# A change to a kernel

A Trainium2 kernel in raw Bass. Each change is traced through the code before it is run; then its result is given, and at the end why.

## The inputs

From the reference program:

~~~python
kernel_name = 'mk_xattn_seq_d4_seqx_r4_843a72'
~~~

The reference program's inputs, by name, type and shape:

~~~text
x: float32 [8, 112, 512]
ctx_2048: float32 [8, 375, 512]
mask_Bx1xSxS2_ff0: float32 [8, 1, 112, 375]
mask_BxS2_bf1: bool [8, 375]
L0_xattn_Wq: float32 [512, 512]
L0_xattn_bq: float32 [512]
L0_xattn_Wk: float32 [512, 128]
L0_xattn_bk: float32 [128]
L0_xattn_Wv: float32 [512, 128]
L0_xattn_bv: float32 [128]
L0_xattn_Wo: float32 [512, 512]
L0_xattn_bo: float32 [512]
L0_xattn_gamma: float32 [512]
L0_xattn_beta: float32 [512]
L1_xattn_Wq: float32 [512, 512]
L1_xattn_bq: float32 [512]
L1_xattn_Wk: float32 [512, 128]
L1_xattn_bk: float32 [128]
L1_xattn_Wv: float32 [512, 128]
L1_xattn_bv: float32 [128]
L1_xattn_Wo: float32 [512, 512]
L1_xattn_bo: float32 [512]
L1_xattn_gamma: float32 [512]
L1_xattn_beta: float32 [512]
L2_xattn_Wq: float32 [512, 512]
L2_xattn_Wk: float32 [512, 512]
L2_xattn_Wv: float32 [512, 512]
L2_xattn_Wo: float32 [512, 512]
L2_xattn_ln_gamma: float32 [512]
L2_xattn_ln_beta: float32 [512]
L2_xattn_gate: float32 [1]
L3_xattn_ln1_scale: float32 [512]
L3_xattn_ln1_offset: float32 [512]
L3_xattn_wq1: float32 [512, 2048]
L3_xattn_bq1: float32 [2048]
L3_xattn_wk1: float32 [512, 2048]
L3_xattn_bk1: float32 [2048]
L3_xattn_wv1: float32 [512, 2048]
L3_xattn_bv1: float32 [2048]
L3_xattn_wo1: float32 [2048, 512]
L3_xattn_bo1: float32 [512]
L3_xattn_bias_k1: float32 [1, 1, 16, 128]
L3_xattn_bias_v1: float32 [1, 1, 16, 128]
L3_xattn_ln2_scale: float32 [512]
L3_xattn_ln2_offset: float32 [512]
L3_xattn_wq2: float32 [512, 2048]
L3_xattn_bq2: float32 [2048]
L3_xattn_wk2: float32 [512, 2048]
L3_xattn_bk2: float32 [2048]
L3_xattn_wv2: float32 [512, 2048]
L3_xattn_bv2: float32 [2048]
L3_xattn_wo2: float32 [2048, 512]
L3_xattn_bo2: float32 [512]
L3_xattn_bias_k2: float32 [1, 1, 16, 128]
L3_xattn_bias_v2: float32 [1, 1, 16, 128]
L3_xattn_ln_mlp_scale: float32 [512]
L3_xattn_ln_mlp_offset: float32 [512]
L3_xattn_w_fc1: float32 [512, 2048]
L3_xattn_b_fc1: float32 [2048]
L3_xattn_w_fc2: float32 [2048, 512]
L3_xattn_b_fc2: float32 [512]
~~~

## The kernel

This version passes the check below. Parts that the changes do not touch are left out, as marked.

~~~python
from contextlib import ExitStack
import concourse.bass as bass
from concourse import mybir
F32 = mybir.dt.float32
F32R = mybir.dt.float32r
U8 = mybir.dt.uint8
ALU = mybir.AluOpType
ACT = mybir.ActivationFunctionType
AX = mybir.AxisListType
P = 128
B, L, D, S = 8, 112, 512, 375
DC = D // P
# ... lines 13 to 17 left out
class Layer:
    def __init__(self, name, groups, qt, kt, vw, dh, heads, keys, scale, links, masked=False):
        self.name, self.groups, self.qt, self.kt, self.vw, self.dh = name, groups, qt, kt, vw, dh
        self.heads, self.keys, self.scale, self.masked = heads, keys, scale, masked
        self.gqa, self.last = name in ("L0", "L1"), name.startswith("L3")
        self.quads = len(heads) // 4
        self.chunks = [(0, P), (P, P), (2 * P, keys - 2 * P)]
        self.wq_parts = 8 if self.gqa else 1
        self.per = dict(
            q_ready=qt // 4, k_ready=kt, v_ready=3, s_ready=len(heads), pt_ready=3 * self.quads,
# ... lines 28 to 30 left out
            ctx_split=2, ctx_landed=16, link=links)
# ... lines 32 to 45 left out
    before = sum(ly.per[name] * ly.groups * B for ly in LAYERS[:i]) + (name not in NO_START)
    return step * LAYERS[i].per[name] + (before + count)
def weights_at(i, group, count):
    before = sum((6 + ly.wq_parts) * ly.groups for ly in LAYERS[:i]) + 1
# ... lines 50 to 52 left out
def build(nc, a, out):
# ... lines 54 to 56 left out
    with ExitStack() as ctx:
        X = ctx.enter_context(nc.sbuf_tensor("X", [L, B, D], F32))
        ident = ctx.enter_context(nc.sbuf_tensor("ident", [P, P], F32))
        minus_half = ctx.enter_context(nc.sbuf_tensor("minus_half", [P, 3], F32))
        prepare_context(nc, a, scratch_ctx, scratch_norm, scratch_w, X, ident, minus_half)
        for ly in (Small("L0", True, 0.25), Small("L1", True, 0.25), Small("L2", False, 32 ** -0.5)):
# ... lines 63 to 65 left out
def prepare_context(nc, a, scratch_ctx, scratch_norm, scratch_w, X, ident, minus_half):
    with ExitStack() as ctx:
        def sb(name, shape, dt=F32):
            return ctx.enter_context(nc.sbuf_tensor(name, shape, dt))
        def sem(name):
            return ctx.enter_context(nc.semaphore(name))
        nat = sb("nat", [P, 2, 3, D])
        normed = sb("normed", [P, 3, D])
        ctx_t = sb("ctx_t", [P, DC, KEYS])
        norm_t = sb("norm_t", [P, DC, KEYS])
        gamma = sb("ctx_gamma", [P, D])
        beta = sb("ctx_beta", [P, D])
        stats = sb("ctx_stats", [P, 3, 6])
# ... lines 79 to 82 left out
        bank = [ctx.enter_context(nc.psum_tensor(f"ctx_bank{i}", [P, 512], F32)) for i in range(8)]
        nat_landed = [sem(f"nat{half}_landed") for half in range(2)]
        vectors_landed, w_landed = sem("ctx_vectors_landed"), sem("w_landed")
        var_ready, rstd_ready = sem("ctx_var_ready"), sem("ctx_rstd_ready")
        cleared, ident_made, link = sem("cleared"), sem("ident_made"), sem("ctx_link")
# ... lines 88 to 91 left out
        settled = sem("head_settled")
        def settle(eng):
            eng.sem_inc(settled, 1)
# ... lines 95 to 145 left out
        def _(vec):
# ... lines 147 to 151 left out
            with vec.Fori(0, B // 2) as pair:
                for half in range(2):
# ... lines 154 to 173 left out
                    vec.tensor_tensor(normed[:], normed[:], gamma[:].unsqueeze(1).broadcast_to([P, 3, D]), ALU.mult)\
                       .then_inc(link, 1)
                    vec.wait_ge(link, LINKS * b + 10)
# ... lines 177 to 179 left out
                    for c in range(DC):
                        vec.wait_ge(norm_turned, 4 * b + c + 1)
                        vec.tensor_copy(norm_t[:, c, 0:S], bank[4 + c][:, 0:S]).then_inc(norm_copied, 1)
        @block.scalar
        def _(act):
            act.sem_inc(ctx_copied, 1)
            act.wait_ge(cleared, 3)
            with act.Fori(0, B) as b:
                act.wait_ge(ctx_stored, 16 * b + 16)
                for c in range(DC):
                    act.wait_ge(ctx_turned, 4 * b + c + 1)
                    act.activation(ctx_t[:, c, 0:S], bank[c][:, 0:S], ACT.Copy).then_inc(ctx_copied, 1)
            for n in range(16):
                act.wait_ge(w_turned, n + 1)
                act.activation(w_t[:, n // 4, n % 4, :], bank[n % 8][:, :], ACT.Copy).then_inc(w_copied, 1)
# ... lines 195 to 228 left out
def norm_rows(vec, chain, stats, x, y, eps, var_ready, rstd_ready, value, settle):
    chain(vec.bn_stats(stats[:, 0:6], x), settle)
    chain(vec.bn_aggr(stats[:, 6:8], stats[:, 0:6]))
    vec.tensor_scalar(stats[:, 8:9], stats[:, 7:8], eps, None, ALU.add).then_inc(var_ready, 1)
    vec.wait_ge(rstd_ready, value)
    chain(vec.tensor_scalar(y, x, stats[:, 6:7], stats[:, 8:9], ALU.subtract, ALU.mult))
class Small:
    def __init__(self, name, gqa, scale):
        self.name, self.gqa, self.scale = name, gqa, scale
        self.heads = 32 if gqa else 16
        self.quads = self.heads // 4
        self.qt = 8 if gqa else 4
# ... lines 241 to 250 stand in the diff
        self.key_after = [slot[self.qt + 3 * t + 2] // 3 for t in range(self.kt)]
        q, s = self.qt // 4, self.quads
        self.per = dict(
            q_ready=q, k_ready=self.kt, v_ready=3, s_ready=self.heads, pt_ready=3 * s, o_ready=s,
            inv_turned=1, spread=self.halves, out_ready=1,
# ... lines 256 to 270 stand in the diff
    def query(self, q, j):
        return (q // 2, 4 * (q % 2) + j) if self.gqa else (j, q)
    def key(self, q, j):
        return (q // 2, 0) if self.gqa else (j, q)
def load_small(nc, a, ly, scratch_w, X, ident, w, h_t, sems):
    with ExitStack() as ctx:
        def sb(name, shape, dt=F32):
            return ctx.enter_context(nc.sbuf_tensor(f"{ly.name}_{name}", shape, dt))
        def sem(name):
            sems.append(nc.alloc_semaphore(f"{ly.name}_{name}"))
            return sems[-1]
# ... lines 282 to 284 left out
        bank = [ctx.enter_context(nc.psum_tensor(f"{ly.name}_turn{i}", [P, 512], F32)) for i in range(4)]
        landed = {n: sem(f"{n}_landed") for n in "qkvo"}
        h_made, h_turned, h_copied = sem("h_made"), sem("h_turned"), sem("h_copied")
        w_high, w_cleared, sel_made = sem("w_high"), sem("w_cleared"), sem("sel_made")
        w_low, v_landed, sel_cleared = sem("w_low"), sem("vectors_landed"), sem("sel_cleared")
        pre = ly.name + "_xattn_"
        gqa = ly.gqa
# ... lines 292 to 326 left out
        def _(pool):
# ... lines 328 to 333 left out
            pool.wait_ge(sel_made, ly.halves)
# ... lines 335 to 355 left out
        def _(vec):
# ... lines 357 to 375 left out
            for n, raw in enumerate((stage["k"], stage["v"], stage_o)):
                vec.wait_ge(w_high, n + 1)
                name = "kvo"[n]
                vec.tensor_tensor(w[f"w{name}_l"][:], raw[:], w[f"w{name}_h"][:], ALU.subtract).then_inc(w_low, 1)
            if gqa:
                vec.wait_ge(v_landed, 16 * 13)
                vec.tensor_scalar(w["bq"][:], w["bq"][:], ly.scale, None, ALU.mult).then_inc(w_low, 1)
# ... lines 383 to 394 left out
def small_attention(nc, a, ly, scratch, scratch_w, X, ident, minus_half):
    sems = []
    with ExitStack() as ctx:
        def sb(name, shape, dt=F32):
            return ctx.enter_context(nc.sbuf_tensor(f"{ly.name}_{name}", shape, dt))
# ... lines 400 to 405 left out
            w |= {n: sb(n, [L, D]) for n in ("bo", "gamma", "beta")}
        else:
            w |= dict(gate=sb("gate", [L, 1]), tanh_gate=sb("tanh_gate", [L, 1]))
        load_small(nc, a, ly, scratch_w, X, ident, w, h_t, sems)
        small_steps(nc, a, ly, scratch, X, ident, minus_half, w, h_t, sems)
    nc.clear_and_free_semaphores(sems)
    nc.all_engine_barrier()
def small_steps(nc, a, ly, scratch, X, ident, minus_half, w, h_t, sems):
    gqa, quads, heads, at = ly.gqa, ly.quads, ly.heads, ly.at
    with ExitStack() as ctx:
        def sb(name, shape, dt=F32):
            return ctx.enter_context(nc.sbuf_tensor(f"{ly.name}_{name}", shape, dt))
        def psum(name):
            return ctx.enter_context(nc.psum_tensor(f"{ly.name}_{name}", [P, 512], F32))
        def sem(name):
            sems.append(nc.alloc_semaphore(f"{ly.name}_{name}"))
            return sems[-1]
# ... lines 423 to 437 left out
        o = sb("o", [P, ly.halves, 4 * L])
        o_h, o_l = (sb(n, [P, ly.halves, 4 * L], F32R) for n in ("o_h", "o_l"))
        y = sb("y", [L, D]) if gqa else None
        neg_max, row_sum, inv_sum = (sb(n, [L, heads]) for n in ("neg_max", "row_sum", "inv_sum"))
        inv_t = sb("inv_t", [heads, L])
        stats = sb("stats", [L, 9])
        A = [psum(f"A{i}") for i in range(2)]
        Sb = [psum(f"S{i}") for i in range(2)]
# ... lines 446 to 466 stand in the diff
        FIRST = [(name, k) for name, _, k in ahead + values_ahead]
        block = ctx.enter_context(nc.Block())
        @block.sync
        def _(sp):
            for name in ly.BY["sp"]:
                sp.sem_inc(s[name], 1)
            def load_context(n):
                wait(sp, "ctx_split", n, 0)
                settle(sp)
                sp.dma_start(ctx_raw[:].rearrange("p c k -> p (c k)"), scratch[n]).then_inc(s["ctx_landed"], 16)
            def load_mask(n):
                if gqa:
                    wait(sp, "max_ready", n, 0)
                    settle(sp)
                    sp.dma_start(mask[:], a["mask_Bx1xSxS2_ff0"][n, 0]).then_inc(s["mask_landed"], 16)
                else:
                    wait(sp, "mask_made", n, 0)
                    settle(sp)
                    sp.dma_start(mask_u8[:], a["mask_BxS2_bf1"][bass.ds(n, 1), :].broadcast_to([L, S]))\
                      .then_inc(s["mask_landed"], 16)
            def stack(n, name, low, hi, lo, dst, order):
                wait(sp, low, n, ly.per[low])
# ... lines 489 to 501 left out
            with sp.Fori(0, B - 1) as n:
                load_context(n + 1)
                load_mask(n + 1)
                stack(n + 1, "k_stacked", "k_lo", k_h, k_l, k_s, "hlh")
                stack(n + 1, "q_stacked", "q_lo", q_h, q_l, q_s, "hhl")
        @block.gpsimd
        def _(pool):
            for name in ly.BY["pool"]:
                pool.sem_inc(s[name], 1)
            def split_context(n):
                wait(pool, "ctx_landed", n, 16)
                if not isinstance(n, int) or n > 0:
                    wait(pool, "v_ready", n, 0)
                settle(pool)
# ... lines 516 to 534 stand in the diff
                act.sem_inc(s[name], 1)
            def project(n, bank, quad=None):
                for k in range(ly.qt // 4):
                    if quad not in (None, ly.query_after[k]):
                        continue
                    wait(act, "q_ready", n, k + 1)
                    if k == 0:
                        wait(act, "q_stacked", n, 0)
                    for t in range(4 * k, 4 * k + 4):
                        src = bank("q_lo", k + 1)[:, (t - 4 * k) * L:(t - 4 * k + 1) * L]
                        if gqa:
                            last = act.activation(q_h[:, t, :], src, ACT.Identity, bias=w["bq"][:, t:t + 1])
                        else:
                            last = act.activation(q_h[:, t, :], src, ACT.Copy)
                    last.then_inc(s["q_hi"], 1)
                for t in range(ly.kt):
# ... lines 551 to 553 left out
                    if t == 0:
                        wait(act, "k_stacked", n, 0)
                    src = bank("k_lo", t + 1)[:, 0:KEYS]
                    if gqa:
                        last = act.activation(k_h[:, t, :], src, ACT.Identity, bias=w["bk"][:])
# ... lines 559 to 574 stand in the diff
                    c = 4 * q + j
                    wait(act, "max_ready", n, c + 1)
                    p = probs[:, q % 2, j, :]
                    act.activation(p, p, ACT.Exp, bias=neg_max[:, c:c + 1], scale=-1.0,
                                   accum_out=row_sum[:, c:c + 1]).then_inc(s["exp_done"], 1)
                def turned(q, c):
                    rows = ROWS[c]
                    wait(act, "pt_ready", n, 3 * q + c + 1)
                    if q >= 2 and c == 0:
                        wait(act, "o_ready", n, q - 1)
                    act.activation(pt_h[0:rows, q % 2, c, :], T[(3 * q + c) % 2][0:rows, 0:4 * L], ACT.Copy)\
                       .then_inc(s["pt_hi"], 1)
                for j in range(4):
                    exp(0, j)
                for q in range(quads):
                    turned(q, 0)
                    exp(q + 1, 0)
                    turned(q, 1)
                    exp(q + 1, 1)
                    exp(q + 1, 2)
                    turned(q, 2)
                    exp(q + 1, 3)
# ... lines 597 to 608 stand in the diff
            all_steps(act, step)
        @block.tensor
        def _(pe):
            def product(out, pairs):
                terms = [(l, r) for (lh, ll), (rh, rl) in pairs for l, r in ((ll, rh), (lh, rl), (lh, rh))]
                for k, (l, r) in enumerate(terms):
                    last = pe.matmul(out, l, r, start=k == 0, stop=k == len(terms) - 1)
                return last
            def queries(n, k, j, to):
                t = 4 * k + j
                for c in range(DC):
                    last = pe.matmul(to[:, j * L:(j + 1) * L], w["wq"][:, c, t * P:(t + 1) * P], h_t[:, n, c, :],
                                     start=c == 0, stop=c == DC - 1)
                if j == 3:
                    last.then_inc(s["q_ready"], 1)
            def keys(n, t, part, to):
                if t == 0 and part == 0:
                    wait(pe, "ctx_split", n, 2)
# ... lines 627 to 633 left out
            def values(n, t, to):
                rows = ROWS[t]
                product(to[0:rows, 0:ly.vw],
                        [((ctx_h[:, c, t * P:t * P + rows], ctx_l[:, c, t * P:t * P + rows]),
                          (w["wv_h"][:, c, :], w["wv_l"][:, c, :])) for c in range(DC)]).then_inc(s["v_ready"], 1)
            for i, (name, k) in enumerate(FIRST):
                if i >= 2:
                    wait(pe, *(FIRST[i - 2][0], 0, FIRST[i - 2][1]))
                if name == "q_lo":
                    for j in range(4):
                        queries(0, k - 1, j, A[i % 2])
                elif name == "k_lo":
                    for part in range(3):
# ... lines 647 to 664 stand in the diff
                        return
                    h = 4 * q + j
                    if h == 0:
                        wait(pe, "k_stacked", n, ly.per["k_stacked"])
                        wait(pe, "q_stacked", n, ly.per["q_stacked"])
# ... lines 670 to 682 left out
                def weigh(q):
                    wait(pe, "pt_lo", n, 3 * q + 3)
                    wait(pe, "o_copied", n, max(q - 1, 0))
                    if q == 0:
                        wait(pe, "v_taken", n, 3)
                    to = O[q % 2]
# ... lines 689 to 692 left out
                    else:
                        for j in range(4):
                            col = slice(32 * (4 * q + j), 32 * (4 * q + j) + 32)
                            last = product(to[0:32, j * L:(j + 1) * L],
# ... lines 697 to 701 left out
                def fill(slot):
                    for kind, k, part in ly.fill[slot] if more else ():
                        use = ("q_lo" if kind == "q" else "k_lo", 1, k + 1)
                        to = bank(use) if part == 0 else bank_of(use, more)
# ... lines 706 to 711 stand in the diff
                    turn(q, 0)
                    fill(3 * q)
                    turn(q, 1)
# ... lines 715 to 717 left out
                        weigh(q - 1)
                    score(q + 1, 3)
                    turn(q, 2)
# ... lines 721 to 742 stand in the diff
            for name in ly.BY["vec"]:
                vec.sem_inc(s[name], 1)
            def project(n, bank, quad=None):
                for k in range(ly.qt // 4):
# ... lines 747 to 749 left out
                    for t in range(4 * k, 4 * k + 4):
                        src = bank("q_lo", k + 1)[:, (t - 4 * k) * L:(t - 4 * k + 1) * L]
                        last = vec.scalar_tensor_tensor(q_l[:, t, :], src, w["bq"][:, t:t + 1] if gqa else 0.0,
                                                        q_h[:, t, :], ALU.add, ALU.subtract)
                    last.then_inc(s["q_lo"], 1)
                for t in range(ly.kt):
                    if quad not in (None, ly.key_after[t]):
                        continue
# ... lines 758 to 767 stand in the diff
                        wait(vec, "v_ready", n, t + 1)
                        chain(vec.tensor_tensor(v_raw[0:rows, t, :], src, w["bv"][0:rows, :], ALU.add))
                        raw = v_raw[0:rows, t, :].rearrange("k (h d) -> k h d", h=8)
                        chain(vec.tensor_copy(v_s[0:rows, t, :, 0, :], raw))
                        vec.tensor_tensor(v_s[0:rows, t, :, 1, :], raw, v_s[0:rows, t, :, 0, :], ALU.subtract)\
                           .then_inc(s["v_taken"], 1)
                    else:
# ... lines 775 to 789 stand in the diff
                    count[0] += 1
# ... lines 791 to 804 stand in the diff
                    vec.tensor_scalar(mask[:], mask_u8[:], 1.0, FLT_MAX, ALU.subtract, ALU.mult).then_inc(mask_half, 1)
                    vec.wait_ge(mask_half, n + 1)
                    vec.tensor_scalar(mask[:], mask[:], 10.0, None, ALU.mult).then_inc(s["mask_made"], 1)
                    wait(vec, "mask_made", n, 1)
                def maximum(q, j):
# ... lines 810 to 813 left out
                    settle(vec)
                    vec.tensor_tensor_reduce(probs[:, q % 2, j, :], Sb[c % 2][0:L, 0:S], mask[:],
                                             -1.0 if gqa else -ly.scale, FLT_MAX, ALU.add, ALU.min,
                                             neg_max[:, c:c + 1]).then_inc(s["max_ready"], 1)
                def turned(q, c):
                    rows = ROWS[c]
                    wait(vec, "pt_hi", n, 3 * q + c + 1)
                    vec.tensor_tensor(pt_l[0:rows, q % 2, c, :], T[(3 * q + c) % 2][0:rows, 0:4 * L],
                                      pt_h[0:rows, q % 2, c, :], ALU.subtract).then_inc(s["pt_lo"], 1)
                def copy_output(q):
                    wait(vec, "o_ready", n, q + 1)
                    vec.tensor_copy(o[32 * (q % 4):32 * (q % 4) + 32, q // 4, :], O[q % 2][0:32, 0:4 * L])\
# ... lines 826 to 833 stand in the diff
                    turned(q, 0)
                    maximum(q + 1, 2)
                    turned(q, 1)
                    maximum(q + 1, 3)
# ... lines 838 to 873 stand in the diff
    k_ready=4, v_ready=3, q_ready=1, s_ready=4, pt_ready=3, o_ready=1, out_ready=1,
    ctx_landed=16,
    k_hi=4, q_hi=1, exp_done=4, pt_act=2, o_hi=1, ctx_hi=4,
    k_lo=4, q_lo=1, max_ready=4, inverse=4, scaled=4, v_taken=3, pt_vec=1, o_lo=1, x_done=1, ctx_lo=4)
WIDE_ZERO = ("k_ready", "v_ready", "q_ready", "s_ready", "pt_ready", "o_ready", "out_ready", "ctx_landed")
WIDE_BY = dict(act=("k_hi", "q_hi", "exp_done", "pt_act", "o_hi", "ctx_hi"),
               vec=("k_lo", "q_lo", "max_ready", "inverse", "scaled", "v_taken", "pt_vec", "o_lo", "x_done",
                    "ctx_lo"))
def wide_attention(nc, a, scratch_ctx, X, ident, minus_half):
    with ExitStack() as ctx:
        def sb(name, shape, dt=F32):
            return ctx.enter_context(nc.sbuf_tensor("wide_" + name, shape, dt))
        def psum(name):
            return ctx.enter_context(nc.psum_tensor("wide_" + name, [P, 512], F32))
        def sem(name):
            return ctx.enter_context(nc.semaphore("wide_" + name))
# ... lines 890 to 895 left out
        wk_h, wk_l, wv_h, wv_l, wo_h, wo_l = (
# ... lines 897 to 902 left out
        o_h, o_l = (sb(n, [P, 4, L], F32R) for n in ("o_h", "o_l"))
        bv = sb("bv", [P, D])
        bo, gamma, beta = (sb(n, [L, D]) for n in ("bo", "gamma", "beta"))
        bq, bq_scaled, bk, bias_k = (sb(n, [P, 4]) for n in ("bq", "bq_scaled", "bk", "bias_k"))
        neg_max, row_sum, inv_sum = (sb(n, [L, 4]) for n in ("neg_max", "row_sum", "inv_sum"))
        stats = sb("stats", [L, B, 6])
        moments = sb("moments", [L, B, 2])
        rstd = sb("rstd", [L, B])
        power_of = sb("power", [L, B])
# ... lines 912 to 914 left out
        O = psum("O")
        s = {n: sem(n) for n in WIDE}
        w_landed = {x: sem(f"w{x}_landed") for x in "qkvo"}
        w_hi = {x: sem(f"w{x}_hi") for x in "qkvo"}
        w_lo = {x: sem(f"w{x}_lo") for x in "kvo"}
        bq_landed, bk_landed, bv_landed, bias_k_landed, bias_v_landed, bq_made, bias_hi, bias_lo = (
            sem(n) for n in ("bq_landed", "bk_landed", "bv_landed", "bias_k_landed", "bias_v_landed", "bq_made",
                             "bias_hi", "bias_lo"))
        norm_landed, stat_made, moment_made, var_ready, rstd_ready, centred, h_made, h_turned, h_copied, bo_added = (
            sem(n) for n in ("norm_landed", "stat_made", "moment_made", "var_ready", "rstd_ready", "centred", "h_made",
                             "h_turned", "h_copied", "bo_added"))
        power_made, settled = sem("power_made"), sem("settled")
        def settle(eng):
            eng.sem_inc(settled, 1)
        def at(name, n, count):
            return n * WIDE[name] + ((0 if name in WIDE_ZERO else 1) + count)
        def wait(eng, name, n, count):
            eng.wait_ge(s[name], at(name, n, count))
# ... lines 933 to 947 left out
        def _(sp):
# ... lines 949 to 959 left out
            def load_vectors(i, g, G, n):
                def part(name):
                    return a[f"L3_xattn_{name}{i + 1}"].rearrange("(g c p) -> g p c", g=GROUPS, p=P)[g]
                first = isinstance(G, int) and G == 0
# ... lines 964 to 1025 left out
        def _(act):
# ... lines 1027 to 1048 left out
            def queries(n, G):
                act.wait_ge(bq_made, G + 1)
                wait(act, "q_ready", n, 1)
                for t in range(4):
                    last = act.activation(q_h[:, t, :], A[1][:, t * L:(t + 1) * L], ACT.Identity,
                                          bias=bq_scaled[:, t:t + 1])
                last.then_inc(s["q_hi"], 1)
            def step(n, b, G, layer_ends, group_ends):
                def key(t):
                    if t == 0:
                        act.wait_ge(bk_landed, G * 16 + 16)
                    wait(act, "k_ready", n, t + 1)
                    act.activation(k_h[:, t, 0:S], A[t % 3][:, 0:S], ACT.Identity, bias=bk[:, t:t + 1])\
                       .then_inc(s["k_hi"], 1)
                def exp(j):
                    wait(act, "max_ready", n, j + 1)
                    act.activation(probs[:, j, :], Sb[j % 2][0:L, 0:KEYS], ACT.Exp, bias=neg_max[:, j:j + 1],
                                   accum_out=row_sum[:, j:j + 1]).then_inc(s["exp_done"], 1)
                key(0)
                key(1)
                key(2)
                exp(0)
                key(3)
                exp(1)
                exp(2)
                exp(3)
                if group_ends and not final(n):
                    queries_weight(G + 1)
                for k, c in enumerate((0, 2)):
                    wait(act, "pt_ready", n, c + 1)
                    act.activation(probs_t[0:ROWS[c] + c // 2, c, :], T[0][0:ROWS[c] + c // 2, 0:4 * L], ACT.Copy)\
                       .then_inc(s["pt_act"], 1)
                if not final(n):
                    if group_ends:
                        high("k", wk_h, G + 1)
                    wait(act, "v_ready", n, 3)
                    context(n + 1)
                wait(act, "o_ready", n, 1)
                act.activation(o_h[:], O[:, 0:4 * L].rearrange("p (h l) -> p h l", h=4), ACT.Copy).then_inc(s["o_hi"], 1)
                if not layer_ends:
                    queries(n + 1, G + 1 if group_ends else G)
                if group_ends and not final(n):
                    high("v", wv_h, G + 1)
                    wait(act, "out_ready", n, 1)
                    high("o", wo_h, G + 1)
                    appended_key(G + 1)
# ... lines 1095 to 1101 left out
            for i in range(2):
                with act.Fori(0, B // 2) as pair:
                    for u in range(2):
                        b = pair * 2 + u
                        act.wait_ge(h_turned, b + (B * i + 3))
                        act.activation(h_t[:, b, :, :], A[u][:, 0:DC * L].rearrange("p (c l) -> p c l", c=DC),
                                       ACT.Copy).then_inc(h_copied, 1)
                queries(i * GROUPS * B, i * GROUPS)
                steps(act, i, step)
        @block.tensor
        def _(pe):
            def product(out, pairs):
                terms = [(l, r) for (lh, ll), (rh, rl) in pairs for l, r in ((ll, rh), (lh, rl), (lh, rh))]
# ... lines 1115 to 1129 stand in the diff
                        wait(pe, "v_taken", n, 0)
                    elif t == 1:
                        wait(pe, "q_lo", n, 1)
                    elif t == 2:
                        wait(pe, "x_done", n, 0)
# ... lines 1135 to 1164 left out
                def turn(c):
# ... lines 1166 to 1173 left out
                    for j in range(4):
                        last = pe.transpose(T[c % 2][0:rows, j * L:(j + 1) * L], probs[:, j, c * P:c * P + rows],
                                            ident[0:L, 0:L])
# ... lines 1177 to 1185 left out
                score(3)
                value(1)
                turn(0)
# ... lines 1189 to 1194 stand in the diff
                wait(pe, "o_lo", n, 0)
                pe.wait_ge(bias_v_landed, G * 16 + 16)
                for j in range(4):
                    for c in range(3):
                        rows = ROWS[c] + c // 2
                        last = pe.matmul(O[:, j * L:(j + 1) * L], v[0:rows, c, j * P:(j + 1) * P],
# ... lines 1201 to 1207 stand in the diff
                product(A[2][0:L, :], [((o_h[:, j, :], o_l[:, j, :]), (wo_h[:, j, :], wo_l[:, j, :]))
                                       for j in range(4)]).then_inc(s["out_ready"], 1)
            pe.sem_inc(h_turned, 2)
            for i in range(2):
                n = i * GROUPS * B
                wait(pe, "v_taken", n, 0)
                with pe.Fori(0, B // 2) as pair:
# ... lines 1215 to 1226 left out
        def _(vec):
            for name in WIDE_BY["vec"]:
                vec.sem_inc(s[name], 1)
            def low(x, hi, lo, G):
                vec.wait_ge(w_hi[x], G + 1)
                vec.tensor_tensor(lo[:], stage[x][:], hi[:], ALU.subtract).then_inc(w_lo[x], 1)
            def appended_key(G):
                vec.wait_ge(bias_hi, G + 1)
                vec.tensor_tensor(k_l[:, :, S:KEYS], bias_k[:].rearrange("p (c o) -> p c o", o=1), k_h[:, :, S:KEYS],
                                  ALU.subtract).then_inc(bias_lo, 1)
# ... lines 1237 to 1241 left out
            def queries(n):
                wait(vec, "q_hi", n, 1)
                for t in range(4):
                    last = vec.scalar_tensor_tensor(q_l[:, t, :], A[1][:, t * L:(t + 1) * L], bq_scaled[:, t:t + 1],
                                                    q_h[:, t, :], ALU.add, ALU.subtract)
                last.then_inc(s["q_lo"], 1)
            def step(n, b, G, layer_ends, group_ends):
                def key(t):
                    wait(vec, "k_hi", n, t + 1)
                    vec.scalar_tensor_tensor(k_l[:, t, 0:S], A[t % 3][:, 0:S], bk[:, t:t + 1], k_h[:, t, 0:S],
                                             ALU.add, ALU.subtract).then_inc(s["k_lo"], 1)
# ... lines 1253 to 1256 left out
                def invert(j):
                    wait(vec, "exp_done", n, j + 1)
                    vec.reciprocal(inv_sum[:, j:j + 1], row_sum[:, j:j + 1]).then_inc(s["inverse"], 1)
# ... lines 1260 to 1263 left out
                def value(t):
# ... lines 1265 to 1267 left out
                    vec.tensor_tensor(v[0:ROWS[t], t, :], A[(t + 1) % 3][0:ROWS[t], :], bv[0:ROWS[t], :], ALU.add)\
                       .then_inc(s["v_taken"], 1)
# ... lines 1270 to 1301 left out
                vec.tensor_tensor(X[:, b, :], A[2][0:L, :], X[:, b, :], ALU.add).then_inc(s["x_done"], 1)
# ... lines 1303 to 1333 left out
def feed_forward(nc, a, X, ident, minus_half, out):
    HB = B // 2
    HL = HB * L
    with ExitStack() as ctx:
        def sb(name, shape, dt=F32):
            return ctx.enter_context(nc.sbuf_tensor(name, shape, dt))
        def psum(name):
            return ctx.enter_context(nc.psum_tensor(name, [P, 512], F32))
        def sem(name):
            return ctx.enter_context(nc.semaphore(name))
        rows = sb("mlp_rows", [L, 2, D])
        in_h, in_l = (sb(n, [P, B, DC, L], F32R) for n in ("in_h", "in_l"))
        gamma, beta, b2 = (sb(n, [L, D]) for n in ("mlp_gamma", "mlp_beta", "b2"))
# ... lines 1347 to 1354 left out
        stats = sb("mlp_stats", [L, 9])
# ... lines 1356 to 1363 left out
        settled = sem("mlp_settled")
        def settle(eng):
            eng.sem_inc(settled, 1)
# ... lines 1367 to 1478 left out
        def _(vec):
# ... lines 1480 to 1483 left out
            with vec.Fori(0, B // 2) as pair:
                for u in range(2):
                    b = pair * 2 + u
                    links = [0]
                    def chain(ins, settle=None, b=b, links=links):
                        links[0] += 1
                        ins.then_inc(link, 1)
                        vec.wait_ge(link, b * 4 + links[0])
                        if settle:
                            settle(vec)
# ... lines 1494 to 1544 left out
~~~

## The check

Each version is built for the chip and then run in the instruction-level simulator with its race detector on. The run must end, and the outputs must be finite and agree with the reference within bounds. A version can fail by a data race, a semaphore race, a deadlock, NaN or inf, wrong values, a read of memory that it has not written, or a refusal by the build. The simulator fills memory that was never written with NaN and refuses most reads of bytes that still belong to an earlier tile.

## Change 1, to the kernel above

~~~diff
--- before.py
+++ after.py
@@ -241,10 +241,9 @@
         self.kt = 1 if gqa else 4
         self.vw = P if gqa else D
         self.halves = self.quads // 4
-        self.links = 6
         work = [("q", k, t) for k in range(self.qt // 4) for t in range(4)]
         work += [("k", t, p) for t in range(self.kt) for p in range(3)]
-        slots = 3 * (5 if gqa else 4)
+        slots = 3 * (6 if gqa else 4)
         slot = [i * slots // len(work) for i in range(len(work))]
         self.fill = [[w for w, at in zip(work, slot) if at == n] for n in range(3 * self.quads)]
         self.query_after = [slot[4 * k + 3] // 3 for k in range(self.qt // 4)]
@@ -256,15 +255,17 @@
             ctx_landed=16, mask_landed=16, q_stacked=16 * 12, k_stacked=16 * 12,
             q_hi=q, k_hi=self.kt, v_hi=3, exp_done=self.heads, pt_hi=3 * s, inv_copied=1, o_hi=1,
             q_lo=q, k_lo=self.kt, v_taken=3, max_ready=self.heads, pt_lo=3 * s, o_copied=s, inv_made=1,
-            o_scaled=self.halves, o_lo=1, x_done=1, mask_made=1, link=self.links,
-            ctx_split=2)
+            o_scaled=self.halves, o_lo=1, x_done=1, mask_made=1, stat_made=1, moment_made=1, var_ready=1,
+            normed=1,
+            ctx_split=2, with_bo=1, rstd_ready=1, with_gamma=1, row_made=1)
     ZERO = ("q_ready", "k_ready", "v_ready", "s_ready", "pt_ready", "o_ready", "inv_turned", "spread",
-            "out_ready", "ctx_landed", "mask_landed")
+            "out_ready", "ctx_landed", "mask_landed", "stat_made", "moment_made", "var_ready", "normed",
+            "with_bo", "rstd_ready", "with_gamma")
     BY = dict(
         act=("q_hi", "k_hi", "v_hi", "exp_done", "pt_hi", "inv_copied", "o_hi"),
         vec=("q_lo", "k_lo", "v_taken", "max_ready", "pt_lo", "o_copied", "inv_made", "o_scaled", "o_lo", "x_done",
-             "mask_made", "link"),
-        pool=("ctx_split",), sp=("q_stacked", "k_stacked"))
+             "mask_made"),
+        pool=("ctx_split", "row_made"), sp=("q_stacked", "k_stacked"))
     def at(self, name, step, count):
         start = 0 if name in self.ZERO else 1
         return step * self.per[name] + (start + count)
@@ -446,21 +447,22 @@
         T = [psum(f"T{i}") for i in range(2)]
         O = [psum(f"O{i}") for i in range(2)]
         s = {n: sem(n) for n in ly.per}
-        var_ready, rstd_ready, settled, v_link, mask_half = (
-            sem(n) for n in ("var_ready", "rstd_ready", "settled", "v_link", "mask_half"))
+        settled, v_link, mask_half = sem("settled"), sem("v_link"), sem("mask_half")
         def settle(eng):
             eng.sem_inc(settled, 1)
         def wait(eng, name, step, count):
             eng.wait_ge(s[name], at(name, step, count))
         def all_steps(eng, body):
-            with eng.Fori(0, B - 1) as n:
-                body(n, True)
-            body(B - 1, False)
+            body(0, True, True)
+            with eng.Fori(1, B - 1) as n:
+                body(n, False, True)
+            body(B - 1, False, False)
         ahead = [("q_lo", 1, k + 1) for k in range(ly.qt // 4)] + [("k_lo", 1, k + 1) for k in range(ly.kt)]
         values_ahead = [("v_taken", 1, t + 1) for t in range(3)]
         spreads = [("o_scaled", 0, k + 1) for k in range(ly.halves)]
-        USES = ahead + [("inv_copied", 0, 1)] + values_ahead + spreads + [("x_done", 0, 1)]
-        LAST_USES = [("inv_copied", 0, 1)] + spreads + [("x_done", 0, 1)]
+        INV, OUT_BEFORE, OUT = ("inv_copied", 0, 1), ("x_done", -1, 1), ("x_done", 0, 1)
+        USES = [OUT_BEFORE] + ahead + [INV] + values_ahead[:1] + spreads + values_ahead[1:]
+        LAST_USES = [OUT_BEFORE, INV] + spreads + [OUT]
         def bank_of(use, more):
             uses = USES if more else LAST_USES
             return A[uses.index(use) % 2]
@@ -516,19 +518,35 @@
                 pool.tensor_copy(ctx_h[:], ctx_raw[:]).then_inc(s["ctx_split"], 1)
                 wait(pool, "ctx_split", n, 1)
                 pool.tensor_tensor(ctx_l[:], ctx_raw[:], ctx_h[:], ALU.subtract).then_inc(s["ctx_split"], 1)
-            def norm(n):
-                pool.wait_ge(var_ready, n + 1)
+            def sum_with_bo(n):
+                wait(pool, "x_done", n, 1)
+                settle(pool)
+                pool.tensor_tensor(y[:], y[:], w["bo"][:], ALU.add).then_inc(s["with_bo"], 1)
+            def power(n):
+                wait(pool, "var_ready", n, 1)
                 pool.tensor_tensor(stats[:, 8:9], stats[:, 8:9], minus_half[0:L, 0:1], ALU.pow)\
-                    .then_inc(rstd_ready, 1)
+                    .then_inc(s["rstd_ready"], 1)
+            def new_row(n):
+                wait(pool, "normed", n, 1)
+                settle(pool)
+                pool.tensor_tensor(y[:], y[:], w["gamma"][:], ALU.mult).then_inc(s["with_gamma"], 1)
+                wait(pool, "with_gamma", n, 1)
+                settle(pool)
+                pool.tensor_tensor(X[:, n, :], y[:], w["beta"][:], ALU.add).then_inc(s["row_made"], 1)
             split_context(0)
             split_context(1)
             with pool.Fori(1, B - 1) as n:
                 if gqa:
-                    norm(n - 1)
+                    sum_with_bo(n - 1)
+                    power(n - 1)
                 split_context(n + 1)
+                if gqa:
+                    new_row(n - 1)
             if gqa:
-                norm(B - 2)
-                norm(B - 1)
+                for n in (B - 2, B - 1):
+                    sum_with_bo(n)
+                    power(n)
+                    new_row(n)
         @block.scalar
         def _(act):
             for name in ly.BY["act"]:
@@ -559,16 +577,16 @@
                     else:
                         last = act.activation(k_h[:, t, :], src, ACT.Copy)
                     last.then_inc(s["k_hi"], 1)
-            def values(n, bank):
+            def values(n, bank, chunks=(0, 1, 2)):
                 if gqa:
                     return
-                if not isinstance(n, int):
+                if not (isinstance(n, int) and n == 0):
                     wait(act, "o_ready", n, 0)
-                for t in range(3):
+                for t in chunks:
                     wait(act, "v_ready", n, t + 1)
                     act.activation(v_h[0:ROWS[t], t, :], bank("v_taken", t + 1)[0:ROWS[t], :], ACT.Copy)\
                        .then_inc(s["v_hi"], 1)
-            def step(n, more):
+            def step(n, first, more):
                 def exp(q, j):
                     if q == quads:
                         return
@@ -597,12 +615,16 @@
                     if more:
                         project(n + 1, lambda name, k: bank_of((name, 1, k), more), q)
                 wait(act, "inv_turned", n, 1)
-                act.activation(inv_t[:], bank_of(("inv_copied", 0, 1), more)[0:heads, 0:L], ACT.Copy)\
+                act.activation(inv_t[:], bank_of(INV, more)[0:heads, 0:L], ACT.Copy)\
                    .then_inc(s["inv_copied"], 1)
                 if more:
-                    values(n + 1, lambda name, k: bank_of((name, 1, k), more))
+                    values(n + 1, lambda name, k: bank_of((name, 1, k), more), (0,))
                 wait(act, "o_scaled", n, ly.halves)
+                if not first:
+                    wait(act, "out_ready", n - 1, 1)
                 act.activation(o_h[:], o[:], ACT.Copy).then_inc(s["o_hi"], 1)
+                if more:
+                    values(n + 1, lambda name, k: bank_of((name, 1, k), more), (1, 2))
             first = lambda name, k: A[FIRST.index((name, k)) % 2]
             project(0, first)
             values(0, first)
@@ -647,18 +669,23 @@
                         keys(0, k - 1, part, A[i % 2])
                 else:
                     values(0, k - 1, A[i % 2])
-            def step(n, more):
+            def output(n, to):
+                wait(pe, "o_lo", n, 1)
+                product(to[0:L, :], [((o_h[:, half, j * L:(j + 1) * L], o_l[:, half, j * L:(j + 1) * L]),
+                                      (w["wo_h"][:, half, j, :], w["wo_l"][:, half, j, :]))
+                                     for half in range(ly.halves) for j in range(4)]).then_inc(s["out_ready"], 1)
+            def step(n, first, more):
                 uses = USES if more else LAST_USES
                 def bank(use):
                     i = uses.index(use)
                     if i >= 2:
                         name, d, k = uses[i - 2]
-                        wait(pe, name, n + d, k)
+                        if not (first and d < 0):
+                            wait(pe, name, n + d, k)
                     else:
                         j = max(j for j in range(len(USES)) if j % 2 == i % 2)
                         name, d, k = USES[j]
-                        wait(pe, name, n + d, k - ly.per[name])
-                        wait(pe, "v_taken", n, 3)
+                        wait(pe, name, n + d - 1, k)
                     return A[i % 2]
                 def score(q, j):
                     if q == quads:
@@ -706,6 +733,10 @@
                         (queries if kind == "q" else keys)(n + 1, k, part, to)
                 for j in range(4):
                     score(0, j)
+                if first:
+                    wait(pe, "v_taken", n, 3)
+                else:
+                    output(n - 1, bank(OUT_BEFORE))
                 for q in range(quads):
                     score(q + 1, 0)
                     score(q + 1, 1)
@@ -721,22 +752,20 @@
                     fill(3 * q + 2)
                 weigh(quads - 1)
                 wait(pe, "inv_made", n, 1)
-                pe.transpose(bank(("inv_copied", 0, 1))[0:heads, 0:L], inv_sum[:], ident[0:L, 0:L])\
-                  .then_inc(s["inv_turned"], 1)
+                pe.transpose(bank(INV)[0:heads, 0:L], inv_sum[:], ident[0:L, 0:L]).then_inc(s["inv_turned"], 1)
                 if more:
-                    for use in values_ahead:
-                        values(n + 1, use[2] - 1, bank(use))
+                    values(n + 1, 0, bank(values_ahead[0]))
                 wait(pe, "inv_copied", n, 1)
                 for half, use in enumerate(spreads):
                     to = bank(use)
                     for j in range(4):
                         last = pe.matmul(to[:, j * L:(j + 1) * L], w["sel"][:, half, j, :], inv_t[:], start=True, stop=True)
                     last.then_inc(s["spread"], 1)
-                to = bank(("x_done", 0, 1))
-                wait(pe, "o_lo", n, 1)
-                product(to[0:L, :], [((o_h[:, half, j * L:(j + 1) * L], o_l[:, half, j * L:(j + 1) * L]),
-                                      (w["wo_h"][:, half, j, :], w["wo_l"][:, half, j, :]))
-                                     for half in range(ly.halves) for j in range(4)]).then_inc(s["out_ready"], 1)
+                if more:
+                    for use in values_ahead[1:]:
+                        values(n + 1, use[2] - 1, bank(use))
+                else:
+                    output(n, bank(OUT))
             all_steps(pe, step)
         @block.vector
         def _(vec):
@@ -758,10 +787,10 @@
                     wait(vec, "k_hi", n, t + 1)
                     vec.scalar_tensor_tensor(k_l[:, t, :], bank("k_lo", t + 1)[:, 0:KEYS], w["bk"][:] if gqa else 0.0,
                                              k_h[:, t, :], ALU.add, ALU.subtract).then_inc(s["k_lo"], 1)
-            def values(n, bank, chain):
+            def values(n, bank, chain, chunks=(0, 1, 2)):
                 if gqa:
                     wait(vec, "v_taken", n, 0)
-                for t in range(3):
+                for t in chunks:
                     rows = ROWS[t]
                     src = bank("v_taken", t + 1)[0:rows, 0:ly.vw]
                     if gqa:
@@ -775,15 +804,6 @@
                         wait(vec, "v_hi", n, t + 1)
                         vec.tensor_tensor(v_l[0:rows, t, :], src, v_h[0:rows, t, :], ALU.subtract)\
                            .then_inc(s["v_taken"], 1)
-            def chain_of(n, start=0):
-                count = [start]
-                def chain(ins, settle=None):
-                    count[0] += 1
-                    ins.then_inc(s["link"], 1)
-                    wait(vec, "link", n, count[0])
-                    if settle:
-                        settle(vec)
-                return chain, count
             def value_chain(n):
                 count = [0]
                 def chain(ins):
@@ -791,14 +811,31 @@
                     ins.then_inc(v_link, 1)
                     vec.wait_ge(v_link, n * 6 + count[0])
                 return chain
-            def new_rows(n):
-                chain, count = chain_of(n)
-                wait(vec, "x_done", n, 1)
-                chain(vec.tensor_tensor(y[:], y[:], w["bo"][:], ALU.add))
-                norm_rows(vec, chain, stats, y[:], y[:], 1e-6, var_ready, rstd_ready, n + 1, settle)
-                chain(vec.tensor_tensor(y[:], y[:], w["gamma"][:], ALU.mult))
-                chain(vec.tensor_tensor(X[:, n, :], y[:], w["beta"][:], ALU.add))
-                assert count[0] == ly.links
+            def take_output(n, bank):
+                if gqa and not (isinstance(n, int) and n == 0):
+                    wait(vec, "row_made", n, 0)
+                wait(vec, "out_ready", n, 1)
+                if gqa:
+                    vec.tensor_tensor(y[:], bank[0:L, :], X[:, n, :], ALU.add).then_inc(s["x_done"], 1)
+                else:
+                    vec.scalar_tensor_tensor(X[:, n, :], bank[0:L, :], w["tanh_gate"][:], X[:, n, :], ALU.mult, ALU.add)\
+                       .then_inc(s["x_done"], 1)
+            def norm(n, part):
+                if part == 0:
+                    wait(vec, "with_bo", n, 1)
+                    settle(vec)
+                    vec.bn_stats(stats[:, 0:6], y[:]).then_inc(s["stat_made"], 1)
+                elif part == 1:
+                    wait(vec, "stat_made", n, 1)
+                    settle(vec)
+                    vec.bn_aggr(stats[:, 6:8], stats[:, 0:6]).then_inc(s["moment_made"], 1)
+                elif part == 2:
+                    wait(vec, "moment_made", n, 1)
+                    vec.tensor_scalar(stats[:, 8:9], stats[:, 7:8], 1e-6, None, ALU.add).then_inc(s["var_ready"], 1)
+                else:
+                    wait(vec, "rstd_ready", n, 1)
+                    vec.tensor_scalar(y[:], y[:], stats[:, 6:7], stats[:, 8:9], ALU.subtract, ALU.mult)\
+                       .then_inc(s["normed"], 1)
             def step(n, first, more):
                 wait(vec, "mask_landed", n, 16)
                 if not gqa:
@@ -826,8 +863,8 @@
                        .then_inc(s["o_copied"], 1)
                 for j in range(4):
                     maximum(0, j)
-                if gqa and not first:
-                    new_rows(n - 1)
+                if not first:
+                    take_output(n - 1, bank_of(OUT_BEFORE, more))
                 for q in range(quads):
                     maximum(q + 1, 0)
                     maximum(q + 1, 1)
@@ -838,36 +875,36 @@
                     if q >= 1:
                         copy_output(q - 1)
                     turned(q, 2)
+                    if gqa and not first:
+                        for part in {0: (0,), 1: (1, 2), 2: (3,)}.get(q, ()):
+                            norm(n - 1, part)
                     if more:
                         project(n + 1, lambda name, k: bank_of((name, 1, k), more), q)
                 wait(vec, "exp_done", n, heads)
                 vec.reciprocal(inv_sum[:], row_sum[:]).then_inc(s["inv_made"], 1)
                 copy_output(quads - 1)
+                chain = value_chain(n + 1)
                 if more:
-                    values(n + 1, lambda name, k: bank_of((name, 1, k), more), value_chain(n + 1))
+                    values(n + 1, lambda name, k: bank_of((name, 1, k), more), chain, (0,))
                 wait(vec, "o_copied", n, quads)
                 for half in range(ly.halves):
                     wait(vec, "spread", n, half + 1)
                     vec.tensor_tensor(o[:, half, :], bank_of(("o_scaled", 0, half + 1), more)[:, 0:4 * L], o[:, half, :],
                                       ALU.mult).then_inc(s["o_scaled"], 1)
+                if more:
+                    values(n + 1, lambda name, k: bank_of((name, 1, k), more), chain, (1,))
                 wait(vec, "o_hi", n, 1)
                 vec.tensor_tensor(o_l[:], o[:], o_h[:], ALU.subtract).then_inc(s["o_lo"], 1)
-                wait(vec, "out_ready", n, 1)
-                res = bank_of(("x_done", 0, 1), more)[0:L, :]
-                if gqa:
-                    vec.tensor_tensor(y[:], res, X[:, n, :], ALU.add).then_inc(s["x_done"], 1)
-                else:
-                    vec.scalar_tensor_tensor(X[:, n, :], res, w["tanh_gate"][:], X[:, n, :], ALU.mult, ALU.add)\
-                       .then_inc(s["x_done"], 1)
+                if more:
+                    values(n + 1, lambda name, k: bank_of((name, 1, k), more), chain, (2,))
             first = lambda name, k: A[FIRST.index((name, k)) % 2]
             project(0, first)
             values(0, first, value_chain(0))
-            step(0, True, True)
-            with vec.Fori(1, B - 1) as n:
-                step(n, False, True)
-            step(B - 1, False, False)
+            all_steps(vec, step)
+            take_output(B - 1, bank_of(OUT, False))
             if gqa:
-                new_rows(B - 1)
+                for part in range(4):
+                    norm(B - 1, part)
 GROUPS = 4
 SCALE = P ** -0.5
 WIDE = dict(
@@ -1115,15 +1152,19 @@
                 for k, (l, r) in enumerate(terms):
                     last = pe.matmul(out, l, r, start=k == 0, stop=k == len(terms) - 1)
                 return last
-            def queries(n, b, G):
-                pe.wait_ge(w_hi["q"], G + 1)
-                wait(pe, "v_taken", n, 0)
-                for t in range(4):
+            def queries(n, b, G, tiles=range(4)):
+                if tiles[0] == 0:
+                    pe.wait_ge(w_hi["q"], G + 1)
+                    if not (isinstance(n, int) and n == 0):
+                        wait(pe, "v_taken", n - 1, 1)
+                for t in tiles:
                     for c in range(DC):
                         last = pe.matmul(A[1][:, t * L:(t + 1) * L], wq[:, c, t * P:(t + 1) * P], h_t[:, b, c, :],
                                          start=c == 0, stop=c == DC - 1)
-                last.then_inc(s["q_ready"], 1)
+                if tiles[-1] == 3:
+                    last.then_inc(s["q_ready"], 1)
             def step(n, b, G, layer_ends, group_ends):
+                following = (n + 1, 0 if group_ends else b + 1, G + 1 if group_ends else G)
                 def key(t):
                     if t == 0:
                         pe.wait_ge(w_lo["k"], G + 1)
@@ -1189,6 +1230,8 @@
                 turn(1)
                 value(2)
                 turn(2)
+                if not layer_ends:
+                    queries(*following, range(0, 2))
                 wait(pe, "v_taken", n, 3)
                 wait(pe, "pt_vec", n, 1)
                 wait(pe, "pt_act", n, 2)
@@ -1201,7 +1244,7 @@
                                          probs_t[0:rows, c, j * L:(j + 1) * L], start=c == 0, stop=c == 2)
                 last.then_inc(s["o_ready"], 1)
                 if not layer_ends:
-                    queries(n + 1, 0 if group_ends else b + 1, G + 1 if group_ends else G)
+                    queries(*following, range(2, 4))
                 pe.wait_ge(w_lo["o"], G + 1)
                 wait(pe, "v_taken", n, 2)
                 wait(pe, "o_lo", n, 1)
~~~

### Trace

1. Hunks in order.
- Constructor: `self.links` dropped; L0/L1 fill slots 15 → 18.
- `per`/`ZERO`/`BY`: `link` out; `stat_made, moment_made, var_ready, normed, with_bo, rstd_ready, with_gamma, row_made` in.
- `all_steps` peels trip 0; the A rotation gets `OUT_BEFORE` first and `values_ahead` split.
- Pool: adds bo, power, gamma, beta (y, stats, X).
- Act: `values` by chunks, new `out_ready` wait before `o_h`.
- PE: `output(n-1)` moves into step n.
- Vec: `take_output` and the four `norm` parts move into step n.
- Wide PE: `queries` split into tiles 0-1 and 2-3, with a new bank wait.

2. Fill tables. L0/L1 have 8 q and 3 k items, so `i*18//11` gives 0,1,3,4,6,8,9,11,13,14,16. `query_after` = 1 and 3, `key_after` = 5; quads = 8, so every item is issued and drained inside the loop. L2 keeps 12 slots for 16 items, the last at 11 of 12.

3. Rotation for L0/L1. USES: OB A0, q1 A1, q2 A0, k A1, INV A0, v1 A1, s1 A0, s2 A1, v2 A0, v3 A1. For i=0, j=8, so the wait is `v_taken` (n,2); for i=1, j=9, `v_taken` (n,3). Those are the previous users of A0 and A1. Later entries wait on the entry two back: q2 on `x_done` n-1, s2 on v1 taken, v2 on half 0 scaled, v3 on half 1 scaled. PE issues in this same order.

4. L2 has 11 entries. Does an odd length break the rotation? v1 A1 (7), s1 A0 (8), v2 A1 (9), v3 A0 (10), then OB A0, q1 A1. The code searches by parity: OB gets j=10, v3, count 3; q1 gets j=9, v2, count 2. Banks are by index, so the wrap is handled.

5. Trip 0. FIRST leaves the last two values on A0 and A1 (six or eight entries). OUT_BEFORE is not written, and `if first: wait(pe, "v_taken", n, 3)` frees both banks. q2 (or k1 in L2), at i=2, skips the `x_done` wait through `first and d < 0`; its bank was already freed by that wait.

6. Last trip. L0/L1: OB A0, INV A1, s1 A0, s2 A1, OUT A0. INV waits `v_taken` (7,3), s1 waits `x_done` (6), OUT waits s1 scaled. L2: OB A0, INV A1, s1 A0, OUT A1; INV waits (7,2), OUT waits INV copied. Vec reads `bank_of(OUT_BEFORE, more)`, A0 in both lists, and `bank_of(OUT, False)` at the end: matching banks.

7. Can the delayed output deadlock? PE step n: scores 0-3, then output(n-1), which needs `o_lo` n-1, written by vec at the end of its step n-1. Vec: four maxima, then `out_ready`. The scores' banks are emptied by those maxima, none behind the output. Act's wait for `out_ready` n-1 sits at the end of step n; PE has passed it long before. No cycle.

8. Tail of a step. PE: INV, v1, spreads, v2, v3. Vec: v1, scale, v2, o_l, v3. Act: inv_t, v1, o_h, v2-v3. In L2, vec's v2 waits `v_hi` 2, act's o_h comes first and needs only `o_scaled` n, already issued by vec, and the old `out_ready`. PE's v2 waits v1 taken, v3 waits `o_scaled`. In L0/L1, s2 waits v1 taken, which vec issues before scaling. Everything advances.

9. o, o_h and o_l reuse. The block removed from vec held `out_ready` after `o_lo`. Next `copy_output` writes o; by then `take_output(n-1)` has waited `out_ready` n-1, and PE's product waited `o_lo`, so the o_l read of o is finished. o_h(n) overwrites what output(n-1) read: closed by `wait(act, "out_ready", n - 1, 1)`. o_l follows `o_hi`, so it is ordered also.

10. The norm chain over y and stats. take_output writes y, `x_done`; pool adds bo, `with_bo`; vec bn_stats, `stat_made`; bn_aggr, `moment_made`; add eps, `var_ready`; pool pow, `rstd_ready`; vec normalises y, `normed`; pool gamma, `with_gamma`, beta into X, `row_made`. Every read-after-write has a completion wait, as the Trainium skill's vector page requires even on one engine. Pool's gamma-to-beta link is waited too, and y, bo, gamma, beta, X are SBUF fp32 [112,512], legal for GpSimd.

11. y reuse: does row_made count right? It starts at 1 by pool, and `wait(vec, "row_made", n, 0)` asks n+1, met after row n-1. For n=0 reached as symbolic `n - 1` in trip 1 it asks 1: the initial increment. For n=7 it asks 8, after row 6. Stats of the next row are covered by the same wait, since row n-1 needed `normed`, after its last stats read.

12. Pool order. Iteration n waits `x_done` and `var_ready` of n-1 before `split_context(n + 1)`. PE wants that context only at slot 13 (quad 4); vec issues var_ready at quad 1, needing only pool's bo sum. Part 3 at quad 2 needs only power. In `new_row(n-1)` pool waits for `normed`, from quad 2. Take_output(n-1) needs row n-2, made in pool iteration n-1, whose split waited on things of earlier steps. The epilogue handles rows 6 and 7; vec runs step 7, then parts for 7. L2 skips all of it, so `y = None` is never touched.

13. Act's peeled trip: `values(1, ...)` must still wait `o_ready` for step 0's weighing. The old test `not isinstance(n, int)` would have skipped it; the new `n == 0` form waits `o_ready` (1,0), that is 4. v_h is safe. In L0/L1, vec's v_s writes follow `copy_output(quads - 1)`.

14. `v_link`: one chain object serves all three chunks, 6 increments per step, matching `n * 6 + count[0]`. `wait(v_taken, n, 0)` repeated for later chunks is already met.

15. inv_t reuse: act overwrites it after `inv_turned` n+1. The skill states that matmuls complete in program order, and `o_scaled` n was also waited on by act. The last `row_made` increment has no waiter before the semaphores are cleared. L2's last `x_done` was equally unwaited, but what Block exit does is not printed; no fault can be read from the lines.

16. Wide. value(t) uses `A[(t + 1) % 3]`, so A[1] holds value 0. queries(n+1) waits `v_taken` (n,1): precisely that drain. key(1)'s earlier use of A[1] lies before value 0. Tiles 0-1 come before the O matmuls, 2-3 after; each column group opens and closes its own accumulation, so clearing bits in the bank harms no open group. `q_ready` comes only with tile 3, and act reads A[1] after it.

17. Could the earlier `w_hi["q"]` wait lock at a group end? Act calls `queries_weight(G + 1)` after exp(3) and before `pt_act`, so it does not sit behind PE's O product. Its body is left out. PE's first call in each layer skips the wait only for n=0 as int; `wait(pe, "v_taken", n, 0)` at the layer start precedes it.

18. Weighing. The riskiest new access is act's overwrite of o_h while the delayed product might still read it, closed by the `out_ready` n-1 wait; next is y under pool and vec, closed by `row_made`. The counts, banks and orders agree in first, middle and last trips. What remains is unseen: the stack body, `queries_weight` and Block exit. The forecast is a pass.

Verdict before the run: it passes the check (chance of passing: 85 in 100).

### Result

The version passed the check.

## Why change 1 passed

A near version deadlocked:

~~~text
DeadlockException: Deadlock detected!
simulate(): machine quiescent with 14 timeline(s) still parked — deadlock:
  Core 0: PE waits for PL, PL waits for DVE, DVE waits for PE.
  The program has branches, so an instruction said to be still to come may never run.
  Core 0: PE is stuck at I-2286 (Matmult, kernel.py:651): L0_ctx_split (Sem169) is 5 and must be >= 7. PL I-945 (TensorCopy, kernel.py:518) would add 1, but comes 8 instructions after I-923, where PL is stuck; 1 more instruction would add to it.
[cut]
~~~

From that version to this one:

~~~diff
--- before.py
+++ after.py
@@ -244,5 +244,5 @@
         work = [("q", k, t) for k in range(self.qt // 4) for t in range(4)]
         work += [("k", t, p) for t in range(self.kt) for p in range(3)]
-        slots = 3 * (5 if gqa else 4)
+        slots = 3 * (6 if gqa else 4)
         slot = [i * slots // len(work) for i in range(len(work))]
         self.fill = [[w for w, at in zip(work, slot) if at == n] for n in range(3 * self.quads)]
@@ -534,17 +534,18 @@
                 settle(pool)
                 pool.tensor_tensor(X[:, n, :], y[:], w["beta"][:], ALU.add).then_inc(s["row_made"], 1)
-            def norm(n):
-                sum_with_bo(n)
-                power(n)
-                new_row(n)
             split_context(0)
             split_context(1)
             with pool.Fori(1, B - 1) as n:
                 if gqa:
-                    norm(n - 1)
+                    sum_with_bo(n - 1)
+                    power(n - 1)
                 split_context(n + 1)
+                if gqa:
+                    new_row(n - 1)
             if gqa:
-                norm(B - 2)
-                norm(B - 1)
+                for n in (B - 2, B - 1):
+                    sum_with_bo(n)
+                    power(n)
+                    new_row(n)
         @block.scalar
         def _(act):
@@ -875,6 +876,7 @@
                         copy_output(q - 1)
                     turned(q, 2)
-                    if gqa and not first and q < 4:
-                        norm(n - 1, q)
+                    if gqa and not first:
+                        for part in {0: (0,), 1: (1, 2), 2: (3,)}.get(q, ()):
+                            norm(n - 1, part)
                     if more:
                         project(n + 1, lambda name, k: bank_of((name, 1, k), more), q)
~~~

The tightest place is L0/L1's Pool stream, where `split_context(n + 1)` follows norm work for row n-1 that depends on vec, while PE needs that context inside the same step. The passing version puts only `sum_with_bo(n - 1)` and `power(n - 1)` first, and `new_row(n - 1)`, which waits for `normed`, after the split. Vec issues `var_ready` at quad 1; the first key item is at slot 8*18//11 = 13, in quad 4.

The near version ran all of `norm(n - 1)` first. Its 15 slots put that item at 8*15//11 = 10, in quad 3, and vec's `norm(n - 1, q)` gave part 3 only after `turned(3, 2)`. That copy needs PE's `turn(3, 2)`, which is behind the fill. So PE waited for Pool, Pool for `normed`, and vec for PE.

The message agrees: `L0_ctx_split` is 5 = 1 + 2*2, after splits 0 and 1. The 7 needed is 2*2 + 1 + 2, for context 2, so n = 1. It puts PL at I-923, before the TensorCopy I-945; that I-923 is the `normed` wait is likely, since the cut text does not name it. The rule comes from the code: each engine's stream is in order, and a wait blocks everything behind it.

Which of the edits would suffice alone is not run.

On a chip. No chip run of this version is shown, and a pass in the simulator leaves that open.

The trace in hindsight. Step 12 decided it: split behind `sum_with_bo` and `power` only, context wanted "only at slot 13 (quad 4)", `var_ready` at quad 1, and part 3 "needs only power". Step 18 ranks the `o_h` overwrite as riskiest; the near run shows that the Pool order was the tight place, and step 12 had closed it. Step 15 rests on the unprinted Block exit, and step 17 on the left-out body of `queries_weight`; the pass settles both for the checker, as well as the unseen `stack` body named in step 18.

To carry over. When work is moved onto another engine's in-order stream ahead of a producer, find the slot where the consumer first needs that product, and check that no wait placed before the producer needs, directly or through other engines, work the consumer issues at or behind that slot.
